# A change to a kernel

A Trainium2 kernel in raw Bass. Each change is traced through the code before it is run; then its result is given, and at the end why.

## The inputs

From the reference program:

~~~python
kernel_name = 'mk_lm_tower_d2_tok_ids768_r4_b6f0ea'
~~~

The reference program's inputs, by name, type and shape:

~~~text
x: int32 [32, 128]
L0_tok_wte: float32 [50257, 192]
L0_tok_W_proj: float32 [512, 192]
L0_tok_ln_w: float32 [192]
L0_tok_ln_b: float32 [192]
L0_tok_W_val: float32 [512, 192]
L0_tok_W_out: float32 [192, 512]
L0_tok_trace0: float32 [8, 64, 64]
L0_attn_W_qkv: float32 [192, 576]
L0_attn_b_qkv: float32 [576]
L0_ffn_Ws: float32 [192, 8]
L0_ffn_bs: float32 [8]
L0_ffn_W1: float32 [8, 192, 768]
L0_ffn_b1: float32 [8, 768]
L0_ffn_W2: float32 [8, 768, 192]
L0_ffn_b2: float32 [8, 192]
L1_attn_Wqk: float32 [16, 192, 192]
L1_attn_Wvk: float32 [16, 12, 192]
L1_ffn_w1: float32 [192, 768]
L1_ffn_b1: float32 [768]
L1_ffn_w2: float32 [768, 192]
L1_ffn_b2: float32 [192]
L1_ffn_router_w: float32 [192, 3]
L1_ffn_router_b: float32 [3]
L1_ffn_w_down: float32 [3, 192, 8]
L1_ffn_w_up: float32 [3, 8, 192]
~~~

## The kernel

This version passes the check below. Parts that the changes do not touch are left out, as marked.

~~~python
from contextlib import ExitStack
import numpy as np
import concourse.bass as bass
from concourse import mybir
P = 128
SEQS, S, D = 32, 128, 192
TOK = SEQS * S
DA, DB = 128, D - 128
DB1 = DB + 1
HEADS0, PH = 8, 64
EXPERTS, F0 = 8, 768
FC = F0 // P
TILES = TOK // P + EXPERTS - 1
HEADS, HO = 16, D // 16
PAIRS = HEADS // 2
LOW, RANK = 3, 8
RD = LOW * RANK + LOW
GS = 4
GROUPS = SEQS // GS
GT = GS * S
# ... lines 21 to 27 stand in the diff
ACT = mybir.ActivationFunctionType
X = mybir.AxisListType.X
def wait(eng, sem, count):
    if isinstance(count, int) and count <= 0:
        return
    assert isinstance(count, int) or count.min_val > 0
    eng.wait_ge(sem, count)
def qa_col(q):
    return slice(q, q + 1) if isinstance(q, int) else bass.ds(q, 1)
def live(step, lag, n, first=0):
# ... lines 38 to 47 left out
class Region:
    def __init__(self, tensor, size):
        self.tensor, self.size, self.at = tensor, size, 0
    def again(self, at=0):
        r = Region(self.tensor, self.size)
        r.at = at
        return r
    def take(self, *shape):
        n = int(np.prod(shape))
        assert self.at + n <= self.size, (self.at, n, self.size)
        v = self.tensor[:, self.at:self.at + n]
        self.at += n
        if len(shape) == 1:
            return v
        names = "abcd"[:len(shape)]
        return v.rearrange(f"p ({' '.join(names)}) -> p {' '.join(names)}", **dict(zip(names, shape)))
    def view(self, *shape):
        return self.again().take(*shape)
class Shared:
    pass
# ... lines 68 to 80 stand in the diff
        k.rd = keep.take(SEQS, RD)
        k.up = keep.take(D)
        k.b1 = keep.take(FC)
        k.ident = keep.take(P)
        k.pmax = keep.take(SEQS)
        k.slot = keep.take(SEQS).bitcast(U32)
        k.tile_expert = keep.take(TILES).bitcast(I32)
# ... lines 88 to 97 stand in the diff
        k.paced = k.sem("paced")
        k.started = k.sem("started")
# ... lines 100 to 110 stand in the diff
    tok, tok2 = k.rows.view(SEQS, D), k.H
    w = k.work.again()
    nrm = w.take(4, D + 1)
    st, mv, ve, rs = w.take(4, 6), w.take(4, 2), w.take(4, 1), w.take(4, 1)
    t_ = k.turned.again()
    nta, ntb = t_.take(SEQS, S + 1), t_.take(SEQS, S + 1)
    zeros = k.wide.again().take(D)
    sem = k.sem
# ... lines 119 to 124 left out
    with nc.Block() as block:
        @block.sync
        def _(sp):
            sp.dma_start(k.ids, A["ids"]).then_inc(ids_in, 16)
            sp.dma_start(k.ident, A["ident"]).then_inc(ident_in, 16)
            sp.wait_ge(zeros_set, 1)
            sp.dma_start(k.sorted_x.rearrange("(t p) d -> p t d", p=P),
                         zeros.unsqueeze(1).to_broadcast([P, TILES, D])).then_inc(k.zero_filled, 16)
            for g in range(GROUPS):
                sp.wait_ge(landed, GS * (g + 1))
                sp.dma_start(tok2[0:S - 2, GS * g:GS * (g + 1), :], tok[2:S, GS * g:GS * (g + 1), :]
                             ).then_inc(shift_dma[g % 2], 16)
                sp.wait_ge(shift_dma[g % 2], 16 * (g // 2 + 1))
                sp.sem_inc(shifted, GS)
            sp.wait_ge(k.zero_filled, 16)
        @block.gpsimd
        def _(pool):
# ... lines 142 to 149 left out
            for s in range(SEQS + 1):
                if s + 3 < SEQS:
                    gather(s + 3)
                if s < SEQS:
                    pool.wait_ge(tok_dma[s % 4], 16 * (s // 4 + 1))
                    pool.sem_inc(landed, 1)
                if s >= 1:
# ... lines 157 to 159 left out
                    pool.tensor_tensor(ve[:, r, :], mv[:, r, 1:2], k.eps, ALU.add).then_inc(eps_in, 1)
# ... lines 161 to 189 left out
        def _(pe):
            pe.wait_ge(ident_in, 16)
            pe.wait_ge(preset, 6)
            for t, j, _ in steps(pe, SEQS, 1, 4):
                if live(t, 1, SEQS):
                    r, b = (j - 1) % 4, k.bank[(j - 1) % 2]
                    first, last = isinstance(t, int) and t == 1, isinstance(t, int) and t == SEQS
# ... lines 197 to 206 left out
        def _(act):
            act.wait_ge(preset, 6)
            for t, j, _ in steps(act, SEQS, 0, 4):
                act.wait_ge(turned_in, t + 1)
                act.copy(nta[:, t, 1:S + 1], k.bank[j % 2][:, 0:S]).then_inc(turned_out, 1)
                act.copy(ntb[0:DB1, t, 1:S + 1], k.bank[j % 2][0:DB1, S:2 * S]).then_inc(turned_out, 1)
def fold_trace(nc, k, A):
# ... lines 214 to 224 left out
    bank, sem = k.bank, k.sem
# ... lines 226 to 228 left out
    with nc.Block() as block:
        @block.sync
        def _(sp):
            for dst, src in (
                (wq[:, 0, :], A["wq_t"][0:DA, :]), (wq[0:DB, 1, :], A["wq_t"][DA:D, :]),
                (wk[:, 0, :], A["wk_t"][0:DA, :]), (wk[0:DB, 1, :], A["wk_t"][DA:D, :]),
                (la, A["ln"][0:DA, :]), (lb[0:DB1, :], A["ln"][DA:D + 1, :]),
                (lta, A["ln_t"][0:DA, :]), (ltb[0:DB, :], A["ln_t"][DA:D, :]),
                (wvt[:, 0, :], A["w_val_t"][0:DA, :]), (wvt[0:DB, 1, :], A["w_val_t"][DA:D, :]),
                (wpt[:, 0, :], A["w_proj_t"][0:DA, :]), (wpt[0:DB, 1, :], A["w_proj_t"][DA:D, :]),
                (wp[0:PH, :, :], A["w_proj_h"]), (wo[0:PH, :, :], A["w_out_h"]),
                (t0[0:PH, :], A["trace0_h"]),
            ):
                sp.dma_start(dst, src).then_inc(weights_in, 16)
        ALL = 16 * 15
        @block.tensor
        def _(pe):
            def two(out, lhs, rhs, chunk_b, signal=None):
                pe.matmul(out, lhs[0], rhs[0], start=True, stop=False)
                mm = pe.matmul(out, lhs[1], rhs[1], start=False, stop=True)
# ... lines 249 to 269 left out
            for h in range(HEADS0):
                b = (3, 4, 5, 6)[h // 2]
                mm = pe.matmul(bank[b][0:PH, D * (h % 2):D * (h % 2 + 1)], trace[0:PH, PH * h:PH * (h + 1)],
# ... lines 273 to 276 left out
            for c, (lo, hi) in enumerate(((0, DA), (DA, D))):
                for h in range(HEADS0):
                    mm = pe.matmul(bank[c][0:hi - lo, 0:D], xt[0:PH, h, lo:hi], wo[0:PH, h, :],
# ... lines 280 to 286 left out
        def _(act):
            act.wait_ge(weights_in, ALL)
            act.mul(t0s[0:PH, :], t0[0:PH, :], DECAY).then_inc(decayed, 1)
            for c, n in enumerate((DA, DB1)):
                act.wait_ge(gram_done, c + 1)
                act.mul(k.gram[0:n, c, :], bank[c][0:n, 0:D + 1], float(D) ** -0.5).then_inc(gram_out, 1)
        @block.vector
        def _(dve):
# ... lines 295 to 304 left out
            dve.scalar_tensor_tensor(trace[0:PH, :], bank[2][0:PH, :], UPD, t0s[0:PH, :],
                                     ALU.mult, ALU.add).then_inc(copied, 1)
# ... lines 307 to 317 left out
def attend_linear(nc, k, A):
    t_ = k.turned.again()
    nta, ntb = t_.take(SEQS, S + 1), t_.take(SEQS, S + 1)
    H, e2, bank, sem = k.H, k.rows.view(SEQS, D), k.bank, k.sem
# ... lines 322 to 325 left out
    ea, et = w.take(2, D), w.take(4, 2, S)
# ... lines 327 to 330 left out
    st, mv, ve, rs = (w.take(2, 4, n) for n in (6, 2, 1, 1))
    small_in, ones_set = sem("b_small_in"), sem("b_ones")
# ... lines 333 to 335 left out
    s_in, s_out, o_in, added = sem("s_in"), sem("s_out"), sem("o_in"), sem("b_added")
    t2_in, t2_out, l_in, l_out, stored = sem("t2_in"), sem("t2_out"), sem("l_in"), sem("l_out"), sem("e2_stored")
    with nc.Block() as block:
        @block.sync
        def _(sp):
# ... lines 341 to 344 left out
            ):
                sp.dma_start(dst, src).then_inc(small_in, 16)
            wd = k.wide.again()
            k.w1a, k.w1b = wd.take(EXPERTS, F0), wd.take(EXPERTS, F0)
            k.w2e = wd.take(EXPERTS, FC, D)
            for q in range(0, EXPERTS, 2):
                sp.dma_start(k.w1a[:, q:q + 2, :], A["w1_e"][0:DA, q:q + 2, :]).then_inc(k.experts_in, 16)
# ... lines 352 to 365 stand in the diff
            for t, j, _ in steps(pool, SEQS, 9, 4):
                if live(t, 0, SEQS):
                    wait(pool, mixed, t - 3)
                    pool.tensor_copy(na[:, j, :], nta[:, t, 0:S]).then_inc(moved, 1)
                    pool.tensor_copy(nb[0:DB1, j, :], ntb[0:DB1, t, 0:S]).then_inc(moved, 1)
                for i, lag in ((0, 3), (1, 9)):
                    if live(t, lag, SEQS):
# ... lines 373 to 381 left out
        def _(pe):
            pe.wait_ge(small_in, 16 * 6)
            for t, j, _ in steps(pe, SEQS, 9, 4):
# ... lines 385 to 390 left out
                if live(t, 3, SEQS):
# ... lines 392 to 395 left out
                    pe.transpose(bank[1][0:DB, S:2 * S], ea[:, r, DA:D], k.ident).then_inc(t1_in, 1)
# ... lines 397 to 515 left out
def route(nc, k):
    lg, oh_w = k.logits, k.turned.again()
    before = k.consts[:, 0:P]
# ... lines 519 to 522 left out
    low, ex, eq, hot, one = (w.take(SEQS, EXPERTS) for _ in range(5))
# ... lines 524 to 529 left out
    e2, bank, sem = k.rows.view(SEQS, D), k.bank, k.sem
# ... lines 531 to 534 left out
    with nc.Block() as block:
        @block.vector
        def _(dve):
# ... lines 538 to 571 left out
            dve.tensor_copy(k.slot, slot_f).then_inc(slots_ready, 1)
# ... lines 573 to 577 left out
        def _(act):
            act.wait_ge(did, 4)
            act.activation(ex, low, ACT.Exp).then_inc(exp_done, 1)
        @block.tensor
        def _(pe):
            pe.wait_ge(did, 8)
            flat = one.rearrange("p s e -> p (s e)")
            pe.matmul(bank[0][:, 0:SEQS * EXPERTS], before, flat, start=True, stop=True).then_inc(ranked, 1)
            pe.matmul(bank[1][:, 0:SEQS * EXPERTS], square, flat, start=True, stop=True).then_inc(ranked, 1)
        @block.gpsimd
        def _(pool):
            pool.wait_ge(k.zero_filled, 16)
            pool.wait_ge(slots_ready, 1)
            for s in range(SEQS):
                pool.indirect_dma_start(k.sorted_x, bass.IndirectOffsetOnAxis(k.slot[:, s:s + 1], 0),
                                        e2[:, s, :], None).then_inc(scattered, 16)
            pool.wait_ge(scattered, 16 * SEQS)
def experts(nc, k, A):
    t_ = k.turned.again()
# ... lines 597 to 607 stand in the diff
    bound = dict(min_val=0, max_val=EXPERTS - 1)
    with nc.Block() as block:
        @block.sync
        def _(sp):
            sp.dma_start(b2, A["b2_e"].partition_broadcast(P)).then_inc(b2_in, 16)
            for t, j, b in steps(sp, TILES, 1, 3):
                if live(t, 0, TILES):
# ... lines 615 to 623 stand in the diff
                if live(t, 1, TILES):
                    s, r = t - 1, (j - 1) % 3
                    e = pe.value_load(k.tile_expert[0:1, bass.ds(s, 1)], **bound)
                    pe.wait_ge(t_out, 2 * s + 2)
                    wait(pe, gelued, 2 * s)
                    for q in range(2):
                        o, c = bank[q][:, 0:HALF], slice(HALF * q, HALF * (q + 1))
# ... lines 631 to 633 left out
                if live(t, 2, TILES):
                    s, r = t - 2, (j - 2) % 3
                    for q in range(2):
                        pe.wait_ge(gelued, 2 * s + 1 + q)
                        wait(pe, v_out, 2 * s - 1 + q)
                        for c in range(3):
                            mm = pe.transpose(bank[2 + q][:, P * c:P * (c + 1)],
                                              hg[:, r, HALF * q + P * c:HALF * q + P * (c + 1)], k.ident)
                        mm.then_inc(v_in, 1)
                if live(t, 3, TILES):
# ... lines 644 to 647 left out
                    for c in range(FC):
                        mm = pe.matmul(bank[4][:, 0:D], ht[:, r, c, :], k.w2e[:, e, c, :],
                                       start=(c == 0), stop=(c == FC - 1))
                    mm.then_inc(w_in, 1)
                if live(t, 0, TILES):
# ... lines 653 to 655 left out
                    pe.transpose(bank[5][0:DB, P:2 * P], xr[:, j, DA:D], k.ident).then_inc(t_in, 1)
        @block.scalar
        def _(act):
            act.wait_ge(ones_set, 3)
            for t, j, b in steps(act, TILES, 3, 3):
# ... lines 661 to 667 left out
                if live(t, 0, TILES):
                    act.wait_ge(t_in, t + 1)
                    wait(act, u_in, 2 * t - 4)
                    act.copy(xt[:, j, 0, :], bank[5][:, 0:P]).then_inc(t_out, 1)
                    act.copy(xt[0:DB, j, 1, :], bank[5][0:DB, P:2 * P]).then_inc(t_out, 1)
                if live(t, 3, TILES):
                    s = t - 3
                    act.wait_ge(y_ready, s + 1)
                    act.dma_start(k.sorted_y[bass.ds(s * P, P), :], yr[:, j, :]).then_inc(y_dma[j], 16)
            for j in range(3):
                act.wait_ge(y_dma[j], 16 * (TILES // 3))
        @block.vector
        def _(dve):
            for r in range(3):
                dve.memset(xt[DB:DB1, r, 1, :], 1.0).then_inc(ones_set, 1)
            dve.wait_ge(b2_in, 16)
            for t, j, b in steps(dve, TILES, 3, 3):
# ... lines 685 to 692 left out
                if live(t, 3, TILES):
                    s = t - 3
                    e = dve.value_load(k.tile_expert[0:1, bass.ds(s, 1)], **bound)
                    dve.wait_ge(w_in, s + 1)
                    wait(dve, y_dma[j], 16 * (b - 1))
# ... lines 698 to 891 stand in the diff
            dve.memset(vz[:, 1, :], 0.0).then_inc(vz_set, 1)
            for r in range(2):
# ... lines 894 to 991 stand in the diff
    g3 = w.take(SEQS, LOW * RANK)
    low, ex, pr, keep, kp, comb = (w.take(SEQS, LOW) for _ in range(6))
    mx, sm, inv, c1, c2, den, dinv = (w.take(SEQS) for _ in range(7))
    AR = LOW * RANK + 1
# ... lines 996 to 1003 left out
    with nc.Block() as block:
# ... lines 1005 to 1053 left out
        def _(act):
            act.wait_ge(did, 2)
            act.activation(ex, low, ACT.Exp).then_inc(exped, 1)
            act.activation(g3, k.rd[:, :, 0:LOW * RANK], ACT.Gelu).then_inc(gelued3, 1)
            for g in groups(act):
                for f in range(FC):
                    act.wait_ge(u_in, FC * g + f + 1)
                    wait(act, o_in, GS * g)
                    act.activation(ht[:, f, :], bank[f % 3][:, :], ACT.Gelu, bias=k.b1[:, f:f + 1]
                                   ).then_inc(gelued, 1)
        @block.tensor
        def _(pe):
            for g in groups(pe):
                e4 = k.e4_all[:, bass.ds(g * GS, GS), :, :]
                for f in range(FC):
# ... lines 1069 to 1073 left out
                    if f == 4:
                        pe.wait_ge(al_in, g + 1)
                        wait(pe, al_out, g)
                        for j in range(GS):
                            mm = pe.transpose(bank[3][0:AR, S * j:S * (j + 1)], al4[:, j, :], k.ident)
                        mm.then_inc(al_t, 1)
                pe.wait_ge(al_out, g + 1)
                for j in range(GS):
# ... lines 1082 to 1085 left out
                    for f in range(FC):
                        pe.wait_ge(gelued, FC * g + f + 1)
                        mm = pe.matmul(o, ht[:, f, c], k.w2[:, f, :], start=False, stop=(f == FC - 1))
                    mm.then_inc(o_in, 1)
        @block.sync
        def _(sp):
            for g in groups(sp):
                for j in range(GS):
                    sp.wait_ge(summed, GS * g + j + 1)
                    sp.dma_start(out[bass.ds((GS * g + j) * S, S), :], ob[:, j, :]).then_inc(stored[j], 16)
            for j in range(GS):
                sp.wait_ge(stored[j], 16 * GROUPS)
def kernel(**inputs):
# ... lines 1099 to 1104 left out
    rd = np.zeros((D + 1, RD), np.float32)
# ... lines 1106 to 1108 left out
    wz = np.zeros((D, PAIRS, 3 * P), np.float32)
# ... lines 1110 to 1114 left out
    lag = place[None, :] - place[:, None]
# ... lines 1116 to 1119 left out
    arrays = {
# ... lines 1121 to 1128 left out
        "ln_t": np.concatenate([np.diag(ln_w), ln_b[:, None]], axis=1),
        "w_val_t": x["L0_tok_W_val"].T, "w_proj_t": x["L0_tok_W_proj"].T,
        "w_proj_h": x["L0_tok_W_proj"].reshape(HEADS0, PH, D).transpose(1, 0, 2),
        "w_out_h": x["L0_tok_W_out"].T.reshape(HEADS0, PH, D).transpose(1, 0, 2),
        "trace0_h": x["L0_tok_trace0"].transpose(1, 0, 2).reshape(PH, HEADS0 * PH),
        "ws_aug": np.concatenate([x["L0_ffn_Ws"], x["L0_ffn_bs"][None]]),
# ... lines 1135 to 1141 stand in the diff
        "up_aug": np.concatenate([x["L1_ffn_w_up"].reshape(LOW * RANK, D), x["L1_ffn_b2"][None]]),
    }
    nc = bacc.Bacc("TRN2", target_bir_lowering=False, num_devices=1)
    sent, args = {}, {}
    for name, a in arrays.items():
        a = np.ascontiguousarray(a)
# ... lines 1148 to 1153 left out
~~~

## The check

Each version is built for the chip and then run in the instruction-level simulator with its race detector on. The run must end, and the outputs must be finite and agree with the reference within bounds. A version can fail by a data race, a semaphore race, a deadlock, NaN or inf, wrong values, a read of memory that it has not written, or a refusal by the build. The simulator fills memory that was never written with NaN and refuses most reads of bytes that still belong to an earlier tile.

## Change 1, to the kernel above

~~~diff
--- before.py
+++ after.py
@@ -21,7 +21,11 @@
 EPS = 1e-5
 DECAY, LR = 0.99, 0.1
 ALPHA = 0.99
+HG, HP = 2, PAIRS // 2
+HT = HG * S
+WZ = PAIRS * 3 * P + D
 F32 = mybir.dt.float32
+F32R = mybir.dt.float32r
 I32 = mybir.dt.int32
 U32 = mybir.dt.uint32
 ALU = mybir.AluOpType
@@ -68,13 +72,13 @@
 def tower(nc, A, out):
     with ExitStack() as ctx:
         k = Shared()
+        k.ctx = ctx
         k.sem = lambda name: ctx.enter_context(nc.semaphore(name))
         def region(name, size):
             return Region(ctx.enter_context(nc.sbuf_tensor(name, [P, size], F32)), size)
         k.bank = [ctx.enter_context(nc.psum_tensor(f"bank{i}", [P, 512], F32)) for i in range(8)]
-        keep = region("keep", 10700)
+        keep = region("keep", 10316)
         k.H = keep.take(SEQS, D)
-        k.wvk = keep.take(2, D)
         k.w1 = keep.take(2, F0)
         k.w2 = keep.take(FC, D)
         k.rdw = keep.take(2, RD)
@@ -88,10 +92,7 @@
         k.ids = keep.take(SEQS).bitcast(I32)
         k.half_neg = keep.take(1)
         k.eps = keep.take(1)
-        k.wide = region("wide", 2 * EXPERTS * F0 + EXPERTS * FC * D)
-        k.rows = region("rows", SEQS * D)
         k.turned = region("turned", 2 * SEQS * (S + 1))
-        k.work = region("work", 6350)
         k.sorted_x = nc.dram_tensor("sorted_x", (TILES * P, D), F32, kind="Internal").ap()
         k.sorted_y = nc.dram_tensor("sorted_y", (TILES * P, D), F32, kind="Internal").ap()
         k.zero_filled = k.sem("zero_filled")
@@ -100,11 +101,23 @@
         k.late_in = k.sem("late_in")
         k.experts_in = k.sem("experts_in")
         k.wz_in = k.sem("wz_in")
-        embed(nc, k, A)
-        fold_trace(nc, k, A)
-        attend_linear(nc, k, A)
-        route(nc, k)
-        experts(nc, k, A)
+        with ExitStack() as left:
+            k.wide = Region(left.enter_context(nc.sbuf_tensor(
+                "wide", [P, 2 * EXPERTS * F0 + EXPERTS * FC * D], F32)), 2 * EXPERTS * F0 + EXPERTS * FC * D)
+            with ExitStack() as right:
+                k.rows = Region(right.enter_context(nc.sbuf_tensor("rows", [P, SEQS * D], F32, side="right")),
+                                SEQS * D)
+                k.work = Region(right.enter_context(nc.sbuf_tensor("work", [P, 6350], F32, side="right")), 6350)
+                embed(nc, k, A)
+                fold_trace(nc, k, A)
+                attend_linear(nc, k, A)
+                route(nc, k)
+            k.wz = ctx.enter_context(nc.sbuf_tensor("wz_high_and_b", [P, 2, WZ], F32R, side="right"))
+            k.raw_a = ctx.enter_context(nc.sbuf_tensor("wz_a", [P, WZ], F32, side="right"))
+            with nc.sbuf_tensor("wz_b", [P, WZ], F32, side="right") as k.raw_b:
+                pass
+            k.wz_low = ctx.enter_context(nc.sbuf_tensor("wz_low", [P, WZ], F32R, side="right"))
+            experts(nc, k, A)
         attend(nc, k, A)
         feed_forward(nc, k, out)
 def embed(nc, k, A):
@@ -352,14 +365,13 @@
                 sp.dma_start(k.w1b[0:DB1, q:q + 2, :], A["w1_e"][DA:D + 1, q:q + 2, :]).then_inc(k.experts_in, 16)
                 sp.dma_start(k.w2e[:, q:q + 2, :, :], A["w2_e"][:, q:q + 2, :, :]).then_inc(k.experts_in, 16)
             for dst, src in (
-                (k.wvk[:, 0, :], A["wvk_t"][0:DA, :]), (k.wvk[0:DB, 1, :], A["wvk_t"][DA:D, :]),
                 (k.w1[:, 0, :], A["w1_l"][0:DA, :]), (k.w1[0:DB, 1, :], A["w1_l"][DA:D, :]),
                 (k.w2, A["w2_l"]), (k.b1, A["b1_l"]), (k.up[0:LOW * RANK + 1, :], A["up_aug"]),
                 (k.rdw[:, 0, :], A["rd_aug"][0:DA, :]), (k.rdw[0:DB1, 1, :], A["rd_aug"][DA:D + 1, :]),
             ):
                 sp.dma_start(dst, src).then_inc(k.late_in, 16)
             sp.wait_ge(k.experts_in, 16 * 12)
-            sp.wait_ge(k.late_in, 16 * 9)
+            sp.wait_ge(k.late_in, 16 * 7)
         @block.gpsimd
         def _(pool):
             pool.wait_ge(ones_set, 6)
@@ -597,11 +609,10 @@
     xr, xt = t_.take(3, D), t_.take(3, 2, P)
     hg, ht, yr = t_.take(3, F0), t_.take(3, FC, P), t_.take(3, D)
     b2 = t_.take(EXPERTS, D)
-    k.wz = k.rows.view(2, PAIRS, 3 * P)
     bank, sem = k.bank, k.sem
     x_dma = [sem(f"x_dma{i}") for i in range(3)]
     y_dma = [sem(f"y_dma{i}") for i in range(3)]
-    b2_in, ones_set = sem("b2_in"), sem("c_ones")
+    b2_in, ones_set, split = sem("b2_in"), sem("c_ones"), sem("c_split")
     t_in, t_out, u_in, gelued = sem("c_t_in"), sem("c_t_out"), sem("c_u_in"), sem("c_gelued")
     v_in, v_out, w_in, y_ready = sem("c_v_in"), sem("c_v_out"), sem("c_w_in"), sem("c_y_ready")
     HALF = F0 // 2
@@ -615,9 +626,19 @@
                     wait(sp, t_in, t - 2)
                     sp.dma_start(xr[:, j, :], k.sorted_x[bass.ds(t * P, P), :]).then_inc(x_dma[j], 16)
                 if isinstance(t, int) and t == 2:
-                    sp.dma_start(k.wz[:, 0, :, :], A["wz"][0:DA]).then_inc(k.wz_in, 16)
-                    sp.dma_start(k.wz[0:DB, 1, :, :], A["wz"][DA:D]).then_inc(k.wz_in, 16)
-            sp.wait_ge(k.wz_in, 32)
+                    sp.dma_start(k.raw_a[:, :], A["wz"][0:DA]).then_inc(k.wz_in, 16)
+                    sp.dma_start(k.raw_b[0:DB, :], A["wz"][DA:D]).then_inc(k.wz_in, 16)
+                    sp.dma_start(k.raw_b[DB:P, :], A["wz"][DA:D]).then_inc(k.wz_in, 16)
+        @block.gpsimd
+        def _(pool):
+            pool.wait_ge(k.wz_in, 48)
+            pool.tensor_copy(k.wz[:, 0, :], k.raw_a[:, :]).then_inc(split, 1)
+            pool.tensor_copy(k.wz[:, 1, :], k.raw_b[:, :]).then_inc(split, 1)
+            pool.wait_ge(split, 2)
+            pool.tensor_tensor(k.wz[DB:P, 1, :], k.raw_b[DB:P, :], k.wz[DB:P, 1, :], ALU.subtract
+                               ).then_inc(split, 1)
+            pool.wait_ge(split, 3)
+            pool.tensor_tensor(k.wz_low[:, :], k.raw_a[:, :], k.wz[:, 0, :], ALU.subtract).then_inc(split, 1)
         @block.tensor
         def _(pe):
             for t, j, b in steps(pe, TILES, 3, 3):
@@ -698,194 +719,214 @@
                     dve.tensor_tensor(yr[:, j, :], bank[4][:, 0:D], b2[:, e, :], ALU.add).then_inc(y_ready, 1)
 def attend(nc, k, A):
     H, bank, sem = k.H, k.bank, k.sem
-    wz = k.wz
-    w = k.wide.again()
-    z = [(w.take(2 * GS, GT), w.take(GS, GT)) for _ in range(2)]
-    cur, ahead = w.take(2, GT), w.take(2, GT)
-    probs = w.take(2, 2 * GS, S)
+    wz, wz_low = k.wz, k.wz_low
+    VALUES = slice(PAIRS * 3 * P, WZ)
+    et = k.ctx.enter_context(nc.sbuf_tensor("tokens_turned", [P, 2, 4, HT], F32R))
+    AH, BH, AL, BL = range(4)
+    z = [k.ctx.enter_context(nc.sbuf_tensor(f"z{h}", [P, 3, 2, HP, HT], F32R)) for h in range(2)]
+    k.free = Region(k.ctx.enter_context(nc.sbuf_tensor("d_free", [P, 7200], F32)), 7200)
+    w = k.free
+    raw = Region(k.raw_a, WZ)
+    probs = raw.take(2, 2 * HP, S)
+    vk = raw.take(4, D)
     vz = w.take(2, 876)
-    vk, e3 = w.take(GS, D), w.take(2, 2 * P)
+    e3, e3s = w.take(2, 2 * P), w.take(2, 2, 2 * P)
     e4, e4t = w.take(2, D), w.take(2, 2, S)
-    neg, sums, rec = w.take(2, 2 * GS), w.take(2, 2 * GS), w.take(2, 2 * GS)
+    neg, sums, rec = w.take(2, 2 * HP), w.take(2, 2 * HP), w.take(2, 2 * HP)
     st, mv, ve, rs = (w.take(2, 4, n) for n in (6, 2, 1, 1))
     k.e4_all = k.turned.again().take(SEQS, 2, S)
     y = k.turned.again(2112).take(SEQS, D)
-    y_dma = [sem(f"yg_dma{i}") for i in range(GROUPS)]
+    YG = 4
+    y_dma = [sem(f"yg_dma{i}") for i in range(SEQS // YG)]
     vz_set, ones_set = sem("vz_set"), sem("d_ones")
     hy, ln3 = sem("d_hy"), [sem("d3_" + n) for n in ("stats", "aggr", "eps", "rstd", "normed")]
     ln4 = [sem("d4_" + n) for n in ("stats", "aggr", "eps", "rstd", "normed")]
-    t3_in, t3_out, cur_in, vk_in, vk_out = (sem("d_" + n) for n in ("t3_in", "t3_out", "cur_in", "vk_in", "vk_out"))
+    split, t3_in, t3_out, vk_in, vk_out = (sem("d_" + n) for n in ("split", "t3_in", "t3_out", "vk_in", "vk_out"))
     z_in = [sem(f"z_in{c}") for c in range(3)]
+    high_out = [sem(f"z_high_out{c}") for c in range(3)]
     z_out = [sem(f"z_out{c}") for c in range(3)]
     s_in = [sem(f"d_s_in{c}") for c in range(2)]
     maxed = [sem(f"d_maxed{c}") for c in range(2)]
     exped = [sem(f"d_exped{c}") for c in range(2)]
     recip, vz_out, pv_in, added = sem("d_recip"), sem("d_vz_out"), sem("d_pv_in"), sem("d_added")
     t4_in, t4_out, e4_kept, r_in, r_out = (sem("d_" + n) for n in ("t4_in", "t4_out", "e4_kept", "r_in", "r_out"))
-    C = 2 * GS
-    LEAD = 10
+    C = 8
+    LEAD = 6
     N = SEQS * 2
     def substeps(eng):
         for n in range(-LEAD, C):
             yield n // C, n % C
-        with eng.Fori(1, GROUPS - 2, 1) as g:
+        with eng.Fori(1, N // C - 1, 1) as g:
             for c in range(C):
                 yield g, c
-        for n in range(C * (GROUPS - 2), N + 5):
+        for n in range(N - C, N + 5):
             yield n // C, n % C
     def on(n, lo=0, hi=N):
         return not isinstance(n, int) or lo <= n < hi
+    def seq_at(g, at):
+        if at % 4 >= HG:
+            return None, None
+        i = HG * (at // 4) + at % 4
+        q = 4 * g + i
+        return (q, i % 4) if on(q, 0, SEQS) else (None, None)
     def seq_ahead(g, c, lag):
-        c -= lag
-        if c >= C - 2:
-            return GS * (g + 2) + c - (C - 2), (c - (C - 2)) % 4
-        if -2 <= c < 0:
-            return GS * (g + 1) + c + 2, c + 2
-        if 0 <= c < 2:
-            return GS * (g + 1) + c + 2, c + 2
-        return None, None
+        return seq_at(g, c - lag + 6)
     def seq_behind(g, c, lag):
-        c -= lag
-        if c >= GS:
-            return GS * g + c - GS, c - GS
-        if -GS <= c < 0:
-            return GS * (g - 1) + c + GS, c + GS
-        return None, None
-    def seqs_on(q):
-        return q is not None and on(q, 0, SEQS)
+        return seq_at(g, c - lag - 2)
     with nc.Block() as block:
         @block.gpsimd
         def _(pool):
             def gather(q):
                 pool.indirect_dma_start(y[:, q, :], None, k.sorted_y,
                                         bass.IndirectOffsetOnAxis(k.slot[:, q:q + 1], 0)
-                                        ).then_inc(y_dma[q // GS], 16)
+                                        ).then_inc(y_dma[q // YG], 16)
             pool.sem_inc(e4_kept, 2)
-            for q in range(GS):
+            for q in range(YG):
                 gather(q)
-            asked = GS
+            asked = YG
             for g, c in substeps(pool):
                 n = C * g + c
                 for q, r, (stats, aggr, eps_in, rstd, normed), i in (
                         (*seq_ahead(g, c, 0), ln3, 0), (*seq_behind(g, c, 1), ln4, 1)):
-                    if seqs_on(q):
+                    if q is not None:
                         pool.wait_ge(aggr, q + 1)
                         pool.tensor_tensor(ve[:, i, r, :], mv[:, i, r, 1:2], k.eps, ALU.add
                                            ).then_inc(eps_in, 1)
                         pool.wait_ge(eps_in, q + 1)
                         pool.tensor_tensor(rs[:, i, r, :], ve[:, i, r, :], k.half_neg, ALU.pow
                                            ).then_inc(rstd, 1)
+                q, r = seq_ahead(g, c, 1)
+                if q is not None:
+                    pool.wait_ge(ln3[4], q + 1)
+                    wait(pool, t3_in, q - 1)
+                    pool.sem_inc(k.paced)
+                    pool.tensor_copy(e3s[:, r % 2, 0, :].bitcast(F32R), e3[:, r % 2, :]).then_inc(split, 1)
+                    pool.wait_ge(split, 2 * q + 1)
+                    pool.tensor_tensor(e3s[:, r % 2, 1, :], e3[:, r % 2, :], e3s[:, r % 2, 0, :], ALU.subtract
+                                       ).then_inc(split, 1)
                 while isinstance(n, int) and asked < SEQS and asked < 2 * (n + LEAD) + 6:
                     gather(asked)
                     asked += 1
                 q, r = seq_behind(g, c, 3)
-                if seqs_on(q):
+                if q is not None:
                     pool.wait_ge(t4_out, 2 * q + 2)
-                    if isinstance(n, int):
-                        wait(pool, ln3[0], min(SEQS, q + 9))
                     pool.tensor_copy(k.e4_all[:, q, 0, :], e4t[:, r % 2, 0, :]).then_inc(e4_kept, 1)
                     pool.tensor_copy(k.e4_all[0:DB, q, 1, :], e4t[0:DB, r % 2, 1, :]).then_inc(e4_kept, 1)
         @block.tensor
         def _(pe):
             pe.wait_ge(vz_set, 2)
             for g, c in substeps(pe):
-                n, half, j = C * g + c, c // GS, c % GS
-                par = c % 2
+                n, half, j = C * g + c, (c // HG) % 2, c % HG
+                par, slot = c % 2, c // 4
                 cols = slice(S * j, S * (j + 1))
                 if on(n):
                     for i in range(3):
-                        pe.wait_ge(z_out[i], n - j + GS)
-                    pe.wait_ge(cur_in, GS * g + j + 1)
-                    za, zc = z[half]
+                        pe.wait_ge(z_out[i], n - j + HG)
+                    e, zz = et[:, slot], z[half]
                     for odd in range(2):
-                        o = bank[odd][:, :].rearrange("p (a b) -> p a b", a=GS)
+                        o = bank[odd][:, :].rearrange("p (a b) -> p a b", a=HP)
                         rows = slice(DB * odd, DB * (odd + 1))
+                        high, low, b = (zz[:, i, odd, :, cols] for i in range(3))
                         wait(pe, exped[odd], n)
-                        pe.matmul(o, cur[:, 0, cols], za[:, odd::2, cols], start=True, stop=False)
-                        pe.matmul(o, cur[rows, 1, cols], zc[rows, :, cols], start=False, stop=True
+                        pe.matmul(o, e[:, AH, cols], high, start=True, stop=False)
+                        pe.matmul(o, e[:, AL, cols], high, start=False, stop=False)
+                        pe.matmul(o, e[:, AH, cols], low, start=False, stop=False)
+                        pe.matmul(o, e[:, BH, cols], b, start=False, stop=False)
+                        pe.matmul(o, e[rows, BL, cols], zz[rows, 2, odd, :, cols], start=False, stop=True
                                   ).then_inc(s_in[odd], 1)
+                if on(n, -HG, N - HG):
+                    src = et[:, (slot + half) % 2]
+                    wait(pe, t3_out, 4 * g + HG * (slot + half + 1))
+                    for i in (2, 0, 1):
+                        wait(pe, z_out[i], n + HG)
+                        for pp in range(2):
+                            m = 3 * P * (HP * (1 - half) + 2 * j + pp) + P * i
+                            m = slice(m, m + P)
+                            o = bank[2 + i][:, HT * pp:HT * (pp + 1)]
+                            pe.matmul(o, wz[:, 0, m], src[:, AH, :], start=True, stop=False)
+                            pe.matmul(o, wz[:, 0, m], src[:, AL, :], start=False, stop=False)
+                            pe.matmul(o, wz_low[:, m], src[:, AH, :], start=False, stop=False)
+                            pe.matmul(o, wz[:, 1, m], src[:, BH, :], start=False, stop=False)
+                            mm = pe.matmul(o, wz[0:DB, 1, m], src[0:DB, BL, :], start=False, stop=True)
+                        mm.then_inc(z_in[i], 1)
                 if on(n - 1):
                     pe.wait_ge(vz_out, 2 * n)
                     for odd in range(2):
                         pe.wait_ge(exped[odd], n)
                     wait(pe, added, n - 1)
-                    for i in range(2 * GS):
+                    for i in range(2 * HP):
                         mm = pe.matmul(bank[5][:, 0:96], probs[:, 1 - par, i, :], vz[:, 1 - par, 96 * i:96 * i + 96],
-                                       start=(i == 0), stop=(i == 2 * GS - 1))
+                                       start=(i == 0), stop=(i == 2 * HP - 1))
                     mm.then_inc(pv_in, 1)
                 q, r = seq_behind(g, c, 4)
-                if seqs_on(q):
+                if q is not None:
                     pe.wait_ge(t4_out, 2 * q + 2)
                     pe.matmul(bank[7][:, 256:256 + RD], e4t[:, r % 2, 0, :], k.rdw[:, 0, :],
                               start=True, stop=False)
                     pe.matmul(bank[7][:, 256:256 + RD], e4t[0:DB1, r % 2, 1, :], k.rdw[0:DB1, 1, :],
                               start=False, stop=True).then_inc(r_in, 1)
-                q1 = GS * (g + 1) + j
-                if half == 0 and on(q1, 0, SEQS):
-                    pe.wait_ge(ln3[4], q1 + 1)
-                    wait(pe, t3_out, q1)
-                    wait(pe, vk_out, GS * g + GS)
-                    pe.transpose(bank[6][:, 0:S], e3[:, j % 2, 0:P], k.ident)
-                    pe.transpose(bank[6][:, S:2 * S], e3[:, j % 2, P:2 * P], k.ident).then_inc(t3_in, 1)
+                q, r = seq_ahead(g, c, 2)
+                if q is not None:
+                    pe.wait_ge(split, 2 * q + 2)
+                    wait(pe, t3_out, q)
+                    for i in range(4):
+                        mm = pe.transpose(bank[6][:, S * i:S * (i + 1)],
+                                          e3s[:, r % 2, i // 2, P * (i % 2):P * (i % 2) + P], k.ident)
+                    mm.then_inc(t3_in, 1)
                 q, r = seq_behind(g, c, 3)
-                if seqs_on(q):
+                if q is not None:
                     pe.wait_ge(ln4[4], q + 1)
                     wait(pe, r_out, q)
                     pe.transpose(bank[7][:, 0:S], e4[:, r % 2, 0:DA], k.ident)
                     pe.transpose(bank[7][0:DB, S:2 * S], e4[:, r % 2, DA:D], k.ident).then_inc(t4_in, 1)
-                if on(n, -GS, N - GS):
-                    src = ahead if half else cur
-                    if half:
-                        pe.wait_ge(t3_out, GS * (g + 2))
-                    else:
-                        pe.wait_ge(cur_in, GS * (g + 1))
-                    if isinstance(n, int) and n == -GS:
-                        pe.wait_ge(k.wz_in, 32)
-                    pair = GS * (1 - half) + j
-                    for i in range(3):
-                        wait(pe, z_out[i], n + GS)
-                        m = slice(P * i, P * (i + 1))
-                        pe.matmul(bank[2 + i][:, :], wz[:, 0, pair, m], src[:, 0, :], start=True, stop=False)
-                        pe.matmul(bank[2 + i][:, :], wz[0:DB, 1, pair, m], src[0:DB, 1, :],
-                                  start=False, stop=True).then_inc(z_in[i], 1)
-                if half == 1 and on(q1, 0, SEQS):
-                    pe.wait_ge(cur_in, q1 + 1)
-                    wait(pe, vk_out, q1)
-                    pe.matmul(bank[6][:, 256:256 + D], cur[:, 0, cols], k.wvk[:, 0, :], start=True, stop=False)
-                    pe.matmul(bank[6][:, 256:256 + D], cur[0:DB, 1, cols], k.wvk[0:DB, 1, :],
-                              start=False, stop=True).then_inc(vk_in, 1)
+                q, r = seq_ahead(g, c, 4)
+                if q is not None:
+                    e, cc = et[:, r // HG], slice(S * (r % HG), S * (r % HG + 1))
+                    o = bank[5][:, 96:96 + D]
+                    wait(pe, vk_out, q)
+                    pe.matmul(o, e[:, AH, cc], wz[:, 0, VALUES], start=True, stop=False)
+                    pe.matmul(o, e[:, AL, cc], wz[:, 0, VALUES], start=False, stop=False)
+                    pe.matmul(o, e[:, AH, cc], wz_low[:, VALUES], start=False, stop=False)
+                    pe.matmul(o, e[:, BH, cc], wz[:, 1, VALUES], start=False, stop=False)
+                    pe.matmul(o, e[0:DB, BL, cc], wz[0:DB, 1, VALUES], start=False, stop=True).then_inc(vk_in, 1)
         @block.scalar
         def _(act):
             act.wait_ge(ones_set, 2)
             for g, c in substeps(act):
-                n, half, j = C * g + c, c // GS, c % GS
+                n, half, j = C * g + c, (c // HG) % 2, c % HG
                 par = c % 2
                 if on(n):
                     for odd in range(2):
                         act.wait_ge(maxed[odd], n + 1)
                         wait(act, pv_in, n - 1)
-                        for i in range(GS):
-                            a = GS * odd + i
+                        for i in range(HP):
+                            a = HP * odd + i
                             ins = act.activation(probs[:, par, a, :], bank[odd][:, S * i:S * (i + 1)], ACT.Exp,
                                                  bias=neg[:, par, a:a + 1], accum_out=sums[:, par, a:a + 1])
                         ins.then_inc(exped[odd], 1)
-                q1 = GS * (g + 1) + j
-                if half == 0 and on(q1, 0, SEQS):
-                    act.wait_ge(t3_in, q1 + 1)
-                    wait(act, z_in[2], C * g + GS)
-                    wait(act, cur_in, GS * (g + 1))
-                    act.copy(ahead[:, :, S * j:S * (j + 1)],
-                             bank[6][:, 0:2 * S].rearrange("p (a b) -> p a b", a=2)).then_inc(t3_out, 1)
+                if on(n, -HG, N - HG):
+                    zz, two = z[1 - half], slice(2 * j, 2 * j + 2)
+                    for i in (2, 0, 1):
+                        act.wait_ge(z_in[i], n + HG + 1)
+                        wait(act, s_in[1], n - j)
+                        b = bank[2 + i][:, :].rearrange("p (a b) -> p a b", a=2)
+                        if i < 2:
+                            act.copy(zz[:, 0, i, two, :], b).then_inc(high_out[i], 1)
+                        else:
+                            act.copy(zz[0:DB, 2, 0, two, :], b[0:DB]).then_inc(high_out[i], 1)
+                            act.copy(zz[DB:P, 2, 1, two, :], b[DB:P]).then_inc(high_out[i], 1)
+                q, r = seq_ahead(g, c, 2)
+                if q is not None:
+                    act.wait_ge(t3_in, q + 1)
+                    wait(act, s_in[1], n - j)
+                    act.copy(et[:, r // HG, :, S * j:S * (j + 1)],
+                             bank[6][:, :].rearrange("p (a b) -> p a b", a=4)).then_inc(t3_out, 1)
                 q, r = seq_behind(g, c, 3)
-                if seqs_on(q):
+                if q is not None:
                     act.wait_ge(t4_in, q + 1)
                     wait(act, e4_kept, 2 * q)
                     act.copy(e4t[:, r % 2, 0, :], bank[7][:, 0:S]).then_inc(t4_out, 1)
                     act.copy(e4t[0:DB, r % 2, 1, :], bank[7][0:DB, S:2 * S]).then_inc(t4_out, 1)
-                if on(n, -GS, N - GS):
-                    act.wait_ge(z_in[1], n + GS + 1)
-                    wait(act, s_in[1], n - j)
-                    act.copy(z[1 - half][0][:, 2 * j + 1, :], bank[3][:, :]).then_inc(z_out[1], 1)
         @block.vector
         def _(dve):
             dve.memset(vz[:, 0, :], 0.0).then_inc(vz_set, 1)
@@ -894,98 +935,99 @@
                 dve.memset(e4t[DB:DB1, r, 1, :], 1.0).then_inc(ones_set, 1)
             dve.wait_ge(vz_set, 2)
             for g, c in substeps(dve):
-                n, half, j = C * g + c, c // GS, c % GS
+                n, half, j = C * g + c, (c // HG) % 2, c % HG
                 par = c % 2
-                q1 = GS * (g + 1) + j
                 if on(n):
                     for odd in range(2):
                         dve.wait_ge(s_in[odd], n + 1)
-                        dve.tensor_reduce(neg[:, par, GS * odd:GS * (odd + 1)],
-                                          bank[odd][:, :].rearrange("p (a b) -> p a b", a=GS),
+                        dve.tensor_reduce(neg[:, par, HP * odd:HP * (odd + 1)],
+                                          bank[odd][:, :].rearrange("p (a b) -> p a b", a=HP),
                                           X, ALU.max, negate=True).then_inc(maxed[odd], 1)
                 q, r = seq_ahead(g, c, 1)
-                if seqs_on(q):
+                if q is not None:
                     dve.wait_ge(ln3[3], q + 1)
-                    wait(dve, t3_in, q - 1)
+                    wait(dve, split, 2 * q - 2)
                     dve.tensor_scalar(e3[:, r % 2, 0:D], H[:, q, :], mv[:, 0, r, 0:1], rs[:, 0, r, :],
                                       ALU.subtract, ALU.mult)
                     dve.tensor_scalar(e3[:, r % 2, D:2 * P], H[:, q, DA:D], mv[:, 0, r, 0:1], rs[:, 0, r, :],
                                       ALU.subtract, ALU.mult).then_inc(ln3[4], 1)
                 q, r = seq_behind(g, c, 2)
-                if seqs_on(q):
+                if q is not None:
                     dve.wait_ge(ln4[3], q + 1)
                     wait(dve, t4_in, q - 1)
                     dve.tensor_scalar(e4[:, r % 2, :], H[:, q, :], mv[:, 1, r, 0:1], rs[:, 1, r, :],
                                       ALU.subtract, ALU.mult).then_inc(ln4[4], 1)
-                if on(n - 1):
-                    dve.wait_ge(pv_in, n)
-                    last = GS * g + (c - 1) % GS if c else GS * g - 1
-                    hcols = slice(96 * (((c - 1) % C) // GS), 96 * (((c - 1) % C) // GS) + 96)
-                    dve.tensor_tensor(H[:, last, hcols], H[:, last, hcols], bank[5][:, 0:96], ALU.add
-                                      ).then_inc(added, 1)
-                q, r = seq_behind(g, c, 4)
-                if seqs_on(q):
-                    dve.wait_ge(r_in, q + 1)
-                    dve.tensor_copy(k.rd[:, q, :], bank[7][:, 256:256 + RD]).then_inc(r_out, 1)
                 qa, ra = seq_ahead(g, c, 0)
-                if seqs_on(qa):
+                if qa is not None:
                     if isinstance(qa, int):
-                        dve.wait_ge(y_dma[qa // GS], 16 * GS)
+                        dve.wait_ge(y_dma[qa // YG], 16 * YG)
                     dve.scalar_tensor_tensor(H[:, qa, :], y[:, qa, :], k.pmax[:, qa_col(qa)], H[:, qa, :],
                                              ALU.mult, ALU.add).then_inc(hy, 1)
-                if half == 1 and on(q1, 0, SEQS):
-                    dve.wait_ge(t3_out, q1 + 1)
-                    if on(n):
-                        dve.wait_ge(s_in[1], n + 1)
-                    wait(dve, z_in[2], C * g + C)
-                    dve.tensor_copy(cur[:, :, S * j:S * (j + 1)], ahead[:, :, S * j:S * (j + 1)]
-                                    ).then_inc(cur_in, 1)
-                if on(n, -GS, N - GS):
-                    dve.wait_ge(z_in[0], n + GS + 1)
-                    wait(dve, s_in[1], n - j)
-                    dve.tensor_copy(z[1 - half][0][:, 2 * j, :], bank[2][:, :]).then_inc(z_out[0], 1)
-                if seqs_on(qa):
-                    dve.wait_ge(hy, qa + 1)
-                    dve.sem_inc(k.paced)
-                    dve.bn_stats(st[:, 0, ra, :], H[:, qa, :]).then_inc(ln3[0], 1)
-                qb, rb = seq_behind(g, c, 1)
-                if seqs_on(qb):
-                    dve.wait_ge(added, n)
-                    dve.sem_inc(k.paced)
-                    dve.bn_stats(st[:, 1, rb, :], H[:, qb, :]).then_inc(ln4[0], 1)
                 if on(n):
                     for odd in range(2):
                         dve.wait_ge(exped[odd], n + 1)
                     dve.reciprocal(rec[:, par, :], sums[:, par, :]).then_inc(recip, 1)
+                if on(n, -HG, N - HG):
+                    zz, two = z[1 - half], slice(2 * j, 2 * j + 2)
+                    for i in (2, 0, 1):
+                        b = bank[2 + i][:, :].rearrange("p (a b) -> p a b", a=2)
+                        if i < 2:
+                            dve.wait_ge(high_out[i], n + HG + 1)
+                            dve.tensor_tensor(zz[:, 1, i, two, :], b, zz[:, 0, i, two, :], ALU.subtract
+                                              ).then_inc(z_out[i], 1)
+                        else:
+                            dve.wait_ge(high_out[i], 2 * (n + HG + 1))
+                            dve.tensor_tensor(zz[DB:P, 2, 0, two, :], b[0:DB], zz[0:DB, 2, 0, two, :],
+                                              ALU.subtract)
+                            dve.tensor_tensor(zz[0:DB, 2, 1, two, :], b[DB:P], zz[DB:P, 2, 1, two, :],
+                                              ALU.subtract).then_inc(z_out[i], 1)
+                if qa is not None:
+                    dve.wait_ge(hy, qa + 1)
+                    dve.sem_inc(k.paced)
+                    dve.bn_stats(st[:, 0, ra, :], H[:, qa, :]).then_inc(ln3[0], 1)
+                if on(n):
+                    q = 4 * g + HG * (c // 4) + j
+                    dve.wait_ge(recip, n + 1)
+                    wait(dve, vk_out, q + 1)
+                    wait(dve, pv_in, n - 1)
+                    for odd in range(2):
+                        at = (HP * odd) * 96 + HO * odd
+                        o = vz[:, par, at:at + 480].rearrange("p (a b) -> p a b", a=HP)[:, :, 0:HO]
+                        v = vk[:, HG * (c // 4) + j, 96 * half:96 * half + 96].rearrange("p (a b) -> p a b", a=HP)
+                        dve.tensor_tensor(o, v[:, :, HO * odd:HO * (odd + 1)],
+                                          rec[:, par, HP * odd:HP * (odd + 1)].unsqueeze(2).to_broadcast(
+                                              [P, HP, HO]), ALU.mult).then_inc(vz_out, 1)
+                q, r = seq_ahead(g, c, 4)
+                if q is not None:
+                    dve.wait_ge(vk_in, q + 1)
+                    dve.tensor_copy(vk[:, r, :], bank[5][:, 96:96 + D]).then_inc(vk_out, 1)
+                if on(n - 1):
+                    dve.wait_ge(pv_in, n)
+                    before = c - 1
+                    last = 4 * g + HG * (before // 4) + before % HG
+                    hcols = 96 * ((before // HG) % 2)
+                    dve.tensor_tensor(H[:, last, hcols:hcols + 96], H[:, last, hcols:hcols + 96],
+                                      bank[5][:, 0:96], ALU.add).then_inc(added, 1)
+                q, r = seq_behind(g, c, 4)
+                if q is not None:
+                    dve.wait_ge(r_in, q + 1)
+                    dve.tensor_copy(k.rd[:, q, :], bank[7][:, 256:256 + RD]).then_inc(r_out, 1)
+                qb, rb = seq_behind(g, c, 1)
+                if qb is not None:
+                    dve.wait_ge(added, n)
+                    dve.sem_inc(k.paced)
+                    dve.bn_stats(st[:, 1, rb, :], H[:, qb, :]).then_inc(ln4[0], 1)
                 for q, r, i, lns in ((qa, ra, 0, ln3), (qb, rb, 1, ln4)):
-                    if seqs_on(q):
+                    if q is not None:
                         dve.wait_ge(lns[0], q + 1)
                         dve.sem_inc(k.paced)
                         dve.bn_aggr(mv[:, i, r, :], st[:, i, r, :]).then_inc(lns[1], 1)
-                if on(n):
-                    dve.wait_ge(recip, n + 1)
-                    wait(dve, vk_out, GS * g + j + 1)
-                    wait(dve, pv_in, n - 1)
-                    for odd in range(2):
-                        at = (GS * odd) * 96 + HO * odd
-                        o = vz[:, par, at:at + 480].rearrange("p (a b) -> p a b", a=GS)[:, :, 0:HO]
-                        v = vk[:, j, 96 * half:96 * half + 96].rearrange("p (a b) -> p a b", a=GS)
-                        dve.tensor_tensor(o, v[:, :, HO * odd:HO * (odd + 1)],
-                                          rec[:, par, GS * odd:GS * (odd + 1)].unsqueeze(2).to_broadcast(
-                                              [P, GS, HO]), ALU.mult).then_inc(vz_out, 1)
-                if on(n, -GS, N - GS):
-                    dve.wait_ge(z_in[2], n + GS + 1)
-                    dve.tensor_copy(z[1 - half][1][:, j, :], bank[4][:, :]).then_inc(z_out[2], 1)
-                if half == 1 and on(q1, 0, SEQS):
-                    dve.wait_ge(vk_in, q1 + 1)
-                    wait(dve, vz_out, 2 * n + 2)
-                    dve.tensor_copy(vk[:, j, :], bank[6][:, 256:256 + D]).then_inc(vk_out, 1)
                 if isinstance(n, int) and n == C - 1:
-                    for i in range(GROUPS):
-                        dve.wait_ge(y_dma[i], 16 * GS)
+                    for i in range(SEQS // YG):
+                        dve.wait_ge(y_dma[i], 16 * YG)
 def feed_forward(nc, k, out):
     H, bank, sem = k.H, k.bank, k.sem
-    w = k.wide.again()
+    w = k.free.again()
     ht, ob = w.take(FC, GT), w.take(GS, D)
     al = w.take(SEQS, LOW * RANK + 1)
     al4, at = w.take(GS, LOW * RANK + 1), w.take(GT)
@@ -1135,7 +1177,7 @@
         "w1_e": np.concatenate([x["L0_ffn_W1"].transpose(1, 0, 2), x["L0_ffn_b1"][None]]),
         "w2_e": x["L0_ffn_W2"].reshape(EXPERTS, FC, P, D).transpose(2, 0, 1, 3),
         "b2_e": x["L0_ffn_b2"],
-        "wz": wz, "wvk_t": x["L1_attn_Wvk"].reshape(D, D).T,
+        "wz": np.concatenate([wz.reshape(D, PAIRS * 3 * P), x["L1_attn_Wvk"].reshape(D, D).T], axis=1),
         "w1_l": x["L1_ffn_w1"], "b1_l": x["L1_ffn_b1"].reshape(FC, P).T,
         "w2_l": x["L1_ffn_w2"].reshape(FC, P, D).transpose(1, 0, 2),
         "rd_aug": rd,
~~~

### Trace

1. Hunks in order.
- Constants: HG=2, HP=4, HT=256, WZ=8*384+192=3264, F32R.
- `tower`: keep 10700 to 10316; `wide` scoped left; `rows`/`work` scoped right; then `wz`, `raw_a`, `raw_b` and `wz_low` on the right, `wz_low` reusing the bytes of `raw_b`.
- `attend_linear`: two loads fewer, wait 16*9 to 16*7.
- `experts`: three loads (48 counts), new gpsimd block on `c_split`.
- `attend`: new `et`, `z`, `d_free`, `e3s`; sems `d_split` and `high_out`; `cur`/`ahead` gone; values move to bank 5; transposes take all of bank 6; LEAD=6; PE, ACT, DVE and Pool orders changed.
- `feed_forward` takes `k.free`; `wz` gains the value columns.

2. Space, bytes per partition.
- keep 41264, turned 33024, wide 86016: 160304.
- With rows 24576 and work 25400: 210280.
- In `experts`: `wz` 26112, `raw_a` 13056, `wz_low` 13056: 212528.
- In `attend`: 41264+33024+52224, `et` 8192, `z` 2*24576, `d_free` 28800: 212656.
- The Trainium skill's SBUF page gives 224 KiB less 16 KiB, which is 212992. Every phase fits.
- `d_free` use in `attend` is 1752+512+1024+384+512+48+48+16+8+8=4312 of 7200. `raw_a` holds 2048+768=2816 of 3264. Both close.

3. Does `wz_low` overwrite `raw_b` too early? Pool waits `k.wz_in, 48` for three loads, copies both parts (split 2), subtracts from `raw_b[DB:P]` (split 3), and runs `pool.wait_ge(split, 3)` before writing `wz_low`. The last read of `raw_b` is complete. `late_in` lost two loads and 16*7 counts the remaining seven. Closed.

4. Layout. `e3` holds a, b, b in 256 columns. Transposes i=0..3 give AH, BH, AL, BL, as `range(4)` names them. `wz[:, 1]` is B high on rows 0:64 and B low on 64:128, so `wz[:, 1, m]` with BH gives both products and `wz[0:DB, 1, m]` with BL the third. DVE writes z's low B rows to the opposite partition half, one PSUM input each. Scores then use `zz[rows, 2, odd]`, whose rows are the high ones written by ACT. The sums are sound.

5. Which sequence runs when? `seq_at` uses i=2*(at//4)+at%4 only where at%4<2.
- Ahead, at=c-lag+6. Lag 0: q=0,1 at n=-6,-5; q=2,3 at n=-2,-1; q=4,5 at n=2,3. Lag 2: q=4,5 at n=4,5. Lag 4 (values): q=0,1 at n=-2,-1; q=2,3 at n=2,3; q=4,5 at n=6,7.
- Behind, at=c-lag-2. Lag 1: q=0,1 at n=3,4. Lag 3 (`t4`): q=0 at n=5, q=1 at n=6. Lag 4 (`rd`): q=0 at n=6, q=1 at n=7.
- In the loop at g=3, c=2 (n=26): `t4` has q=11, `rd` q=10, values q=14. The tail reaches n=68; q=31's lag 4 falls on n=67. Coverage is complete.

6. Is `et[:,0]` overwritten while in use? At n=4 ACT waits `s_in[1]` >= 4, so scores 0..3 are done. PE's values at n=6 read q=4 behind the z wait `4 * g + HG * (slot + half + 1)` = 6 on `t3_out`. z's other half is guarded by `wait(act, s_in[1], n - j)`, and DVE follows through `high_out`. Closed.

7. Bank 5 holds pv at 0:96 and values at 96:288. PE's pv at step n waits `added` >= n-1, and DVE's add of step n-1 comes after that step's value copy. The values written at step n precede DVE's add of step n, because DVE first waits `vk_in`. No collision. That ordering makes DVE's step depend on the end of PE's step, which must be tested against the other waits.

8. The removed Pool wait on `ln3[0]` guarded y under `e4_all`. Writing q reaches word 256(q+1); y[q'] starts at 2112+192q'. Overlap needs q' < q+(64q-1856)/192, at most q+0.67, so q'<=q. y[q] was consumed before `t4` of q could exist. All gathers are issued by n=7 (2*13+6=32) and DVE waits for them at `n == C - 1`. Closed.

9. PE order in one step: scores, z, pv, `rd` matmul (behind 4), `e3s` transposes (ahead 2), `t4` transposes (behind 3), values (ahead 4). The `t4` part runs `wait(pe, r_out, q)`. DVE order: reduce, e3, e4, hy, reciprocal, z low, stats, vz, value copy with `dve.wait_ge(vk_in, q + 1)`, add, then the copy to `k.rd` with `.then_inc(r_out, 1)`. Can these meet in a cycle?

10. Step n=6 (g=0, c=6):
- PE issues the `rd` matmul for q=0, giving r_in 1. No ahead-2 sequence exists here (at=10, 10%4=2).
- PE reaches `t4` for q=1: `ln4[4]` >= 2 comes from DVE's lag 2 early in step 6, but `wait(pe, r_out, q)` needs r_out >= 1. No earlier `rd` copy exists, since q=0's is in DVE step 6.
- DVE in step 6 reaches the value copy for q=4: `vk_in` >= 5. Steps -2,-1,2,3 supplied four. The fifth comes from PE's value matmul for q=4, placed after the blocked `t4` in PE's stream.
- r_out's only increment stands after the value copy in DVE's stream.

11. Could another engine break the cycle? r_out is incremented only by DVE's `tensor_copy(k.rd...)`, and vk_in only by PE's last value matmul. `e4_kept` has an initial `sem_inc` of 2, but r_out has none. A semaphore wait on PE holds the instructions behind it: the Trainium skill's TensorE page limits reordering to LDWEIGHTS pull-ahead, with matmuls in program order. DVE is strict FIFO by the same page. The cycle is closed.

12. Does anything stop the run before n=6? At n=5 PE's `t4` for q=0 has wait count 0 and returns at once; DVE's step 5 has no value copy (at=7, 7%4=3). At n=2,3 the values for q=2,3 have no `t4` beside them. Steps through 5 therefore progress. Step 6 then blocks.

13. Weighing: space fits narrowly, and the operand layout and buffer reuse traced above close. The one fault found is certain on every schedule. PE waits on r_out >= 1 before the value matmul of q=4, and DVE waits on vk_in >= 5 before the `rd` copy of q=0. The forecast is a deadlock in `attend` at substep 6.

Verdict before the run: it deadlocks (chance of passing: 4 in 100).

### Result

The version deadlocked.

~~~text
DeadlockException: Deadlock detected!
simulate(): machine quiescent with 24 timeline(s) still parked — deadlock:
  core 0 I-4771: parked on SemWait { wait: SyncWait { sync_type: semaphore, id: 194, ant_name: Some("d3_aggr"), wait_mode: sem_ge_imm, wait_value: Some(7), wait_reg: None }, receive_overhead_ns: 35 }
  core 0 I-5570: parked on SemWait { wait: SyncWait { sync_type: semaphore, id: 231, ant_name: Some("d_r_out"), wait_mode: sem_ge_imm, wait_value: Some(1), wait_reg: None }, receive_overhead_ns: 29 }
  core 0 I-6984: parked on SemWait { wait: SyncWait { sync_type: semaphore, id: 227, ant_name: Some("d_t4_in"), wait_mode: sem_ge_imm, wait_value: Some(2), wait_reg: None }, receive_overhead_ns: 4 }
[cut]
~~~

## Trying a fix

Step 10 found it: the parked `d_r_out` wait for 1 is PE's `wait(pe, r_out, q)` at q=1, substep 6. The `d_t4_in` wait for 2 and `d3_aggr` wait for 7 follow from it. The `k.rd` copy must precede DVE's `vk_in` wait.

~~~diff
--- before.py
+++ after.py
@@ -998,4 +998,8 @@
                                           rec[:, par, HP * odd:HP * (odd + 1)].unsqueeze(2).to_broadcast(
                                               [P, HP, HO]), ALU.mult).then_inc(vz_out, 1)
+                q, r = seq_behind(g, c, 4)
+                if q is not None:
+                    dve.wait_ge(r_in, q + 1)
+                    dve.tensor_copy(k.rd[:, q, :], bank[7][:, 256:256 + RD]).then_inc(r_out, 1)
                 q, r = seq_ahead(g, c, 4)
                 if q is not None:
@@ -1009,8 +1013,4 @@
                     dve.tensor_tensor(H[:, last, hcols:hcols + 96], H[:, last, hcols:hcols + 96],
                                       bank[5][:, 0:96], ALU.add).then_inc(added, 1)
-                q, r = seq_behind(g, c, 4)
-                if q is not None:
-                    dve.wait_ge(r_in, q + 1)
-                    dve.tensor_copy(k.rd[:, q, :], bank[7][:, 256:256 + RD]).then_inc(r_out, 1)
                 qb, rb = seq_behind(g, c, 1)
                 if qb is not None:
~~~

PE issues the `rd` matmul before its `t4` part, so DVE can raise `r_out` without the values; PE then passes `t4` and raises `vk_in`. The value copy still precedes the add, which keeps bank 5 ordered. No count or byte changes. Bank 7 stays guarded by `r_in` and `r_out`. The remaining risk is a race or wrong value after substep 6, which the deadlock kept from running. Chance of passing: 82 in 100.

The patched version passed the check.

The pass confirms that copying `rd` ahead of the `vk_in` wait cures the cycle; the patched version was not run on a chip. It gives up only the change's placing of that copy. No count and no wait value changes. "The `k.rd` copy must precede DVE's `vk_in` wait" is too strong: issuing PE's value matmuls before its `t4` part would break the same cycle, which no run tested.

## Why change 1 failed

The rule is that an in-order stream must not hold back an increment behind a wait that the other stream can satisfy only after receiving it. It comes from the code plus the Trainium skill's TensorE page: matmuls stay in program order and DVE is FIFO.

In the earlier kernel the same PE wait was safe, because DVE copied `rd` before it reached any wait on matmuls that PE issues after its `t4` part in the same step. A chip would hang too (not run).

The trace in hindsight. The forecast was right. Steps 9 to 11 decided it, and the printed wait on `d_r_out` bears them out; step 12 held as well. One detail of step 10 is false: it places the `ln4[4]` increment for sequence 1 in DVE's step 6, but `seq_behind(g, c, 2)` gives at=2 there and so no sequence. The increment comes at substep 5 (at=1). The forecast does not depend on it, since the count is 2 before PE's wait on `r_out` either way.

The failing run stopped at substep 6 and so could not settle the bank 5 ordering of step 7 or the `e4_all` overlap of step 8 beyond it. The patched version ran to the end and passed the check with both as the change left them, which agrees with those two steps.

To carry over. When a change reorders blocks in two in-order instruction streams that signal each other, write out both streams for each combination of lagged blocks that can share a step, and check that no wait stands ahead of an increment that the other stream needs before it can satisfy that wait.
